# Setup of the padded conv and distance buffers moved from Pool to VectorE, with a semaphore of its own, and later placement of the expert-bias transpose and the routing-state wait

A Trainium2 kernel in raw Bass, reviewed for correctness before it was run.

## The reference

~~~python
import numpy as np
import jax
import jax.numpy as jnp
def _softmax(x, axis=-1):
    return jax.nn.softmax(x, axis=axis)
def _gelu(x):
    return jax.nn.gelu(x, approximate=True)
def _silu(x):
    return jax.nn.silu(x)
def _sigmoid(x):
    return jax.nn.sigmoid(x)
def _layernorm(x, axis=-1, eps=1e-05):
    m = jnp.mean(x, axis=axis, keepdims=True)
    v = jnp.var(x, axis=axis, keepdims=True)
    return (x - m) / jnp.sqrt(v + eps)
def _scatter_add(tgt, idx, src, axis=0):
    return tgt.at[idx].add(src)
def _segment_sum(src, seg, n):
    return jax.ops.segment_sum(src, seg, n)
kernel_name = 'mk_adj_ffn_d1_adj_r2_ab33bd'
def setup_inputs(seed: int=0):
    np.random.seed(seed)
    _w = jnp.asarray
    def _rec_inputs():
        import jax
        import jax.numpy as jnp
        _gk = jax.random.key(seed)
        x = 7.22e-05 + 1 * jax.random.normal(jax.random.fold_in(_gk, 1), (128, 128, 128), jnp.float32)
        _a = jax.random.bernoulli(jax.random.fold_in(_gk, 2), 0.0625, (128, 128, 128))
        _a = jnp.logical_or(_a, jnp.swapaxes(_a, -1, -2))
        _a = jnp.logical_or(_a, jnp.eye(128, dtype=bool))
        _af = _a.astype(jnp.float32)
        adj = _af
        return (x, adj)
    x, adj = _rec_inputs()
    def _L0_gnn_setup():
        import jax, jax.numpy as jnp
        import numpy as np
        from jax import lax
        DIM = 128
        EPS = 1e-05
        def _bn(h, g, b, m, v):
            scale = g / jnp.sqrt(v + EPS)
            return h * scale[None, :, None] + (b - m * scale)[None, :, None]
        def _conv1d(h, w, pad):
            return lax.conv_general_dilated(h, w, window_strides=(1,), padding=[(pad, pad)], dimension_numbers=('NCH', 'OIH', 'NCH'))
        key = jax.random.key(seed)
        ks = jax.random.split(key, 16)
        bs, n, d = (16, 1024, DIM)
        s = 0.05
        return {'x': jax.random.normal(ks[0], (bs, n, d), jnp.float32), 'mask': jnp.ones((bs, n, n), jnp.float32), 'w_se': jax.random.normal(ks[1], (3, d), jnp.float32) * s, 'b_se': jnp.zeros((3,), jnp.float32), 'conv1_w': jax.random.normal(ks[2], (d, d, 1), jnp.float32) * s, 'bn1_g': jnp.ones((d,), jnp.float32), 'bn1_b': jnp.zeros((d,), jnp.float32), 'bn1_m': jnp.zeros((d,), jnp.float32), 'bn1_v': jnp.ones((d,), jnp.float32), 'conv2_w': jax.random.normal(ks[3], (d, d, 17), jnp.float32) * s, 'bn2_g': jnp.ones((d,), jnp.float32), 'bn2_b': jnp.zeros((d,), jnp.float32), 'bn2_m': jnp.zeros((d,), jnp.float32), 'bn2_v': jnp.ones((d,), jnp.float32), 'w_msg': jax.random.normal(ks[4], (d, d), jnp.float32) * s, 'b_msg': jnp.zeros((d,), jnp.float32), 'w_ih': jax.random.normal(ks[5], (3 * d, 2 * d), jnp.float32) * s, 'b_ih': jnp.zeros((3 * d,), jnp.float32), 'w_hh': jax.random.normal(ks[6], (3 * d, d), jnp.float32) * s, 'b_hh': jnp.zeros((3 * d,), jnp.float32)}
    _L0_gnn_all = _L0_gnn_setup()
    _L0_gnn_in = {k: v for k, v in _L0_gnn_all.items() if k in ('w_se', 'b_se', 'conv1_w', 'bn1_g', 'bn1_b', 'bn1_m', 'bn1_v', 'conv2_w', 'bn2_g', 'bn2_b', 'bn2_m', 'bn2_v', 'w_msg', 'b_msg', 'w_ih', 'b_ih', 'w_hh', 'b_hh')}
    del _L0_gnn_all
    def _L0_ffn_setup():
        import jax, jax.numpy as jnp
        import numpy as np
        B, K, D = (256, 16, 128)
        E = 32
        H = int(D * 0.25)
        key = jax.random.key(seed)
        ks = jax.random.split(key, 7)
        d_rs = D ** (-0.5)
        h_rs = H ** (-0.5)
        x = jax.random.normal(ks[0], (B, K, D), dtype=jnp.float32)
        router_w = jax.random.uniform(ks[1], (E, D), jnp.float32, -d_rs, d_rs)
        router_b = jax.random.uniform(ks[2], (E,), jnp.float32, -d_rs, d_rs)
        W1 = jax.random.uniform(ks[3], (E, D, H), jnp.float32, -h_rs, h_rs)
        b1 = jax.random.uniform(ks[4], (E, H), jnp.float32, -h_rs, h_rs)
        W2 = jax.random.uniform(ks[5], (E, H, D), jnp.float32, -d_rs, d_rs)
        b2 = jax.random.uniform(ks[6], (E, D), jnp.float32, -d_rs, d_rs)
        return {'x': x, 'router_w': router_w, 'router_b': router_b, 'W1': W1, 'b1': b1, 'W2': W2, 'b2': b2}
    _L0_ffn_all = _L0_ffn_setup()
    _L0_ffn_in = {k: v for k, v in _L0_ffn_all.items() if k in ('router_w', 'router_b', 'W1', 'b1', 'W2', 'b2')}
    del _L0_ffn_all
    return {'x': x, 'adj': adj, 'L0_gnn_w_se': _L0_gnn_in['w_se'], 'L0_gnn_b_se': _L0_gnn_in['b_se'], 'L0_gnn_conv1_w': _L0_gnn_in['conv1_w'], 'L0_gnn_bn1_g': _L0_gnn_in['bn1_g'], 'L0_gnn_bn1_b': _L0_gnn_in['bn1_b'], 'L0_gnn_bn1_m': _L0_gnn_in['bn1_m'], 'L0_gnn_bn1_v': _L0_gnn_in['bn1_v'], 'L0_gnn_conv2_w': _L0_gnn_in['conv2_w'], 'L0_gnn_bn2_g': _L0_gnn_in['bn2_g'], 'L0_gnn_bn2_b': _L0_gnn_in['bn2_b'], 'L0_gnn_bn2_m': _L0_gnn_in['bn2_m'], 'L0_gnn_bn2_v': _L0_gnn_in['bn2_v'], 'L0_gnn_w_msg': _L0_gnn_in['w_msg'], 'L0_gnn_b_msg': _L0_gnn_in['b_msg'], 'L0_gnn_w_ih': _L0_gnn_in['w_ih'], 'L0_gnn_b_ih': _L0_gnn_in['b_ih'], 'L0_gnn_w_hh': _L0_gnn_in['w_hh'], 'L0_gnn_b_hh': _L0_gnn_in['b_hh'], 'L0_ffn_router_w': _L0_ffn_in['router_w'], 'L0_ffn_router_b': _L0_ffn_in['router_b'], 'L0_ffn_W1': _L0_ffn_in['W1'], 'L0_ffn_b1': _L0_ffn_in['b1'], 'L0_ffn_W2': _L0_ffn_in['W2'], 'L0_ffn_b2': _L0_ffn_in['b2']}
def reference(x, adj, L0_gnn_w_se, L0_gnn_b_se, L0_gnn_conv1_w, L0_gnn_bn1_g, L0_gnn_bn1_b, L0_gnn_bn1_m, L0_gnn_bn1_v, L0_gnn_conv2_w, L0_gnn_bn2_g, L0_gnn_bn2_b, L0_gnn_bn2_m, L0_gnn_bn2_v, L0_gnn_w_msg, L0_gnn_b_msg, L0_gnn_w_ih, L0_gnn_b_ih, L0_gnn_w_hh, L0_gnn_b_hh, L0_ffn_router_w, L0_ffn_router_b, L0_ffn_W1, L0_ffn_b1, L0_ffn_W2, L0_ffn_b2):
    import jax
    import jax.numpy as jnp
    def _L0_gnn_ref(x, mask, w_se, b_se, conv1_w, bn1_g, bn1_b, bn1_m, bn1_v, conv2_w, bn2_g, bn2_b, bn2_m, bn2_v, w_msg, b_msg, w_ih, b_ih, w_hh, b_hh):
        import jax, jax.numpy as jnp
        import numpy as np
        from jax import lax
        DIM = 128
        EPS = 1e-05
        def _bn(h, g, b, m, v):
            scale = g / jnp.sqrt(v + EPS)
            return h * scale[None, :, None] + (b - m * scale)[None, :, None]
        def _conv1d(h, w, pad):
            return lax.conv_general_dilated(h, w, window_strides=(1,), padding=[(pad, pad)], dimension_numbers=('NCH', 'OIH', 'NCH'))
        d = x.shape[-1]
        xc = jnp.transpose(x, (0, 2, 1))
        h = _bn(_conv1d(xc, conv1_w, 0), bn1_g, bn1_b, bn1_m, bn1_v)
        h = jax.nn.relu(h)
        h = _bn(_conv1d(h, conv2_w, 8), bn2_g, bn2_b, bn2_m, bn2_v)
        x_conv = jnp.transpose(jax.nn.relu(h + xc), (0, 2, 1))
        s = x @ w_se.T + b_se
        sq = jnp.sum(s * s, axis=-1)
        dist = sq[:, :, None] + sq[:, None, :] - 2.0 * jnp.einsum('bnd,bmd->bnm', s, s)
        A = jnp.exp(-dist) * mask
        msg = jax.nn.relu(x @ w_msg.T + b_msg)
        x_nmp = jnp.einsum('bnm,bmd->bnd', A, msg)
        x_in = jnp.concatenate([x_conv, x_nmp], axis=-1)
        gi = x_in @ w_ih.T + b_ih
        gh = x @ w_hh.T + b_hh
        gi_r, gi_z, gi_n = (gi[..., :d], gi[..., d:2 * d], gi[..., 2 * d:])
        gh_r, gh_z, gh_n = (gh[..., :d], gh[..., d:2 * d], gh[..., 2 * d:])
        r = jax.nn.sigmoid(gi_r + gh_r)
        z = jax.nn.sigmoid(gi_z + gh_z)
        nn_ = jnp.tanh(gi_n + r * gh_n)
        return (1.0 - z) * nn_ + z * x
    def _L0_ffn_ref(x, router_w, router_b, W1, b1, W2, b2):
        import jax, jax.numpy as jnp
        import numpy as np
        B, K, D = (256, 16, 128)
        E = 32
        H = int(D * 0.25)
        xf = x.reshape(-1, D)
        logits = xf @ router_w.T + router_b
        idx = jnp.argmax(logits, axis=-1)
        w1t = jnp.take(W1, idx, axis=0)
        h = jnp.einsum('nd,ndh->nh', xf, w1t) + jnp.take(b1, idx, axis=0)
        h = jax.nn.relu(h)
        w2t = jnp.take(W2, idx, axis=0)
        out = jnp.einsum('nh,nhd->nd', h, w2t) + jnp.take(b2, idx, axis=0)
        out = jax.nn.relu(out)
        return out.reshape(x.shape)
    x = x + _L0_gnn_ref(_layernorm(x, axis=-1), adj, L0_gnn_w_se, L0_gnn_b_se, L0_gnn_conv1_w, L0_gnn_bn1_g, L0_gnn_bn1_b, L0_gnn_bn1_m, L0_gnn_bn1_v, L0_gnn_conv2_w, L0_gnn_bn2_g, L0_gnn_bn2_b, L0_gnn_bn2_m, L0_gnn_bn2_v, L0_gnn_w_msg, L0_gnn_b_msg, L0_gnn_w_ih, L0_gnn_b_ih, L0_gnn_w_hh, L0_gnn_b_hh)
    x = x + _L0_ffn_ref(_layernorm(x, axis=-1), L0_ffn_router_w, L0_ffn_router_b, L0_ffn_W1, L0_ffn_b1, L0_ffn_W2, L0_ffn_b2)
    return x
_drawn_inputs = setup_inputs
def setup_inputs(seed=0):
    import zlib
    import numpy as np
    out = dict(_drawn_inputs(seed))
    spreads = {'L0_gnn_b_se': (0.0, 0.8),
     'L0_gnn_bn1_g': (1.0, 0.578),
     'L0_gnn_bn1_b': (0.0, 0.346),
     'L0_gnn_bn1_m': (0.0, 0.322),
     'L0_gnn_bn1_v': (1.0, 0.6),
     'L0_gnn_bn2_g': (1.0, 0.2),
     'L0_gnn_bn2_b': (0.0, 0.45),
     'L0_gnn_bn2_m': (0.0, 0.44),
     'L0_gnn_bn2_v': (1.0, 0.6),
     'L0_gnn_b_msg': (0.0, 0.1),
     'L0_gnn_b_ih': (0.0, 0.1),
     'L0_gnn_b_hh': (0.0, 0.281)}
    factors = {'L0_ffn_b1': 6.365}
    for name, (base, spread) in spreads.items():
        noise = np.random.default_rng([zlib.crc32(name.encode()), seed]).standard_normal(out[name].shape)
        drawn = base * np.exp(spread * noise) if base else spread * noise
        out[name] = jnp.asarray(drawn.astype(out[name].dtype))
    for name, factor in factors.items():
        out[name] = (out[name] * factor).astype(out[name].dtype)
    return out
~~~

## The kernel before

This version passed the check below.

Parts that the change does not touch are left out, as marked.

~~~python
from contextlib import ExitStack
import numpy as np
import concourse.bass as bass
from concourse import mybir
GRAPHS, NODES, D = 128, 128, 128
TAPS = 17
PAD = TAPS // 2
EXPERTS, HID = 32, 32
EPS = 1e-5
QG = 4
QUADS = GRAPHS // QG
TOK = QG * NODES
PADDED = NODES + 2 * PAD
TOKENS = GRAPHS * NODES
TILE = 128
TILES = (TOKENS + EXPERTS * (TILE - 1)) // TILE
TILES += -TILES % 8
FILLS = 16
R_X, R_N, R_ID, ROW = 0, D, 2 * D, 2 * D + 4
NO_TOKEN = 1 << 20
TG = 4
GROUPS = TILES // TG
LOOP_FIRST, LOOP_LAST = 4, 29
BN_VECTORS, BIASES, SMALL_ONES = 8, 6, 5
BANKS = (5, 6, 7, 4, 2, 3, 0, 1)
W_CONV2, W_CONV1 = 0, TAPS
W_IH_CONV = TAPS + 1
W_IH_NMP = W_IH_CONV + 3
W_HH = W_IH_NMP + 3
W_MSG = W_HH + 3
W_SMALL = W_MSG + 1
ROUTER_COL = W_SMALL * 128
SE_COL = ROUTER_COL + EXPERTS
SE_ROWS = 67
WT_COLS = SE_COL + SE_ROWS
class Step:
    def __init__(self, n, it=None):
        self.n, self.it, self.par, self.lap = n, it, n % 2, n % self.every
    def __add__(self, k):
        return type(self)(self.n + k, self.it)
    def exists(self):
        return self.it is not None or 0 <= self.n < self.count
    def index(self):
        return self.n if self.it is None else self.every * self.it + self.n
    def events(self):
        return self.n + 1 if self.it is None else self.every * self.it + (self.n + 1)
    def loads(self):
        n = self.n // self.every + 1
        return 16 * n if self.it is None else 16 * self.it + 16 * n
class Quad(Step):
    count, every = QUADS, 2
class Group(Step):
    count, every = GROUPS, 4
def wait_quad(eng, sem, q):
    if q.n >= 0:
        eng.wait_ge(sem, q.events())
def pass_quad(eng, sem, q, passed):
    if q.n >= 0:
        eng.wait_ge(sem, q.events())
        eng.sem_inc(passed, 1)
def wait_dma(eng, sems, q):
    if q.n >= 0:
        eng.wait_ge(sems[q.lap], q.loads())
def run_steps(eng, step):
    for n in range(-1, LOOP_FIRST):
        step(Quad(n))
    with eng.Fori(0, (LOOP_LAST - LOOP_FIRST + 1) // 2) as it:
        for k in range(2):
            step(Quad(LOOP_FIRST + k, it))
    for n in range(LOOP_LAST + 1, QUADS + 2):
        step(Quad(n))
def run_groups(eng, step):
    for n in range(4):
        step(Group(n))
    with eng.Fori(0, GROUPS // 4 - 1) as it:
        for k in range(4):
            step(Group(4 + k, it))
    for n in range(GROUPS, GROUPS + 2):
        step(Group(n))
def program(nc, a, out):
    f32, f32r, bf16 = mybir.dt.float32, mybir.dt.float32r, mybir.dt.bfloat16
    i32, u32 = mybir.dt.int32, mybir.dt.uint32
    ALU, ACT, AX = mybir.AluOpType, mybir.ActivationFunctionType, mybir.AxisListType
    ctx = ExitStack()
    def sb(name, shape, dt=f32):
        return ctx.enter_context(nc.sbuf_tensor(name, shape, dt))
    def sem(name):
        return ctx.enter_context(nc.semaphore(name))
    def sems(name, n):
        return [sem(f"{name}{i}") for i in range(n)]
    with ctx:
        x_v = a["x"].rearrange("(q g) t d -> q t g d", g=QG)
        adj_v = a["adj"].rearrange("(q g) t d -> q t g d", g=QG)
        out_rows = out.rearrange("b t d -> (b t) d")
        sorted_rows = nc.dram_tensor("sorted_rows", [TILES * TILE, ROW], f32).ap()
# ... lines 96 to 98 left out
        wmsg = sb("wmsg", [128, 128])
        w1b1 = sb("w1b1", [128, EXPERTS, HID + 1])
        b1_nat, b1_turned = sb("b1_nat", [EXPERTS, HID]), sb("b1_turned", [HID, EXPERTS])
        w2b2 = sb("w2b2", [HID + 1, EXPERTS * D])
        bmsg_parts = sb("bmsg_parts", [65, 128], bf16)
        ones_bf = sb("ones_bf", [128, 128], bf16)
# ... lines 105 to 122 left out
        h1 = sb("h1", [128, 2, TOK])
        h1_hi = sb("h1_hi", [128, 2, QG, PADDED], f32r)
        h1_lo = sb("h1_lo", [128, 2, QG, PADDED], f32r)
        dist_l = sb("dist_l", [SE_ROWS, 2, TOK])
        dist_r = sb("dist_r", [SE_ROWS, 2, TOK])
        msg = sb("msg", [128, 2, TOK])
        att = sb("att", [128, 2, TOK])
# ... lines 130 to 157 left out
        SHIFT = EXPERTS // 2
# ... lines 159 to 168 left out
        HALVES = -(-TILES // 128)
        tile_start = sb("tile_start", [128, HALVES])
        has_tile = sb("has_tile", [128, HALVES, EXPERTS])
        tile_cmp = sb("tile_cmp", [128, HALVES, EXPERTS])
        tile_e = sb("tile_e", [128, HALVES])
        tile_expert = sb("tile_expert", [1, HALVES * 128], i32)
        rows_in = row
        ids = sb("ids", [128, 4, TG], i32)
        t_ynT = xnT
        t_w1 = sb("t_w1", [128, 2, TG, HID + 1])
        t_hid = sb("t_hid", [HID + 1, 2, TOK])
        t_out = xn
        flat = work[:, :, :].rearrange("p a n -> p (a n)")
        c2_raw = flat[:, 0:2176]
        ih_raw = flat[:, 2176:2944]
        hh_raw = flat[:, 2944:3328]
        c1_raw = flat[:, 3328:3456]
        msg_raw = flat[:, 3456:3584]
        rout_raw = flat[0:EXPERTS, 3584:3712]
        se_raw = flat[0:SE_ROWS, 3712:3840]
        bm_raw = flat[0:65, 3840:3968]
        bm_rest = flat[0:65, 3968:4096]
        fill_row = sb("fill_row", [128, ROW])[:, :]
        bm_p = sb("bm_p", [65, 128], bf16)
        ints = sb("ints", [128, EXPERTS], i32)
        bank = [ctx.enter_context(nc.psum_tensor(f"bank{i}", [128, TOK], f32)) for i in range(8)]
        x_loaded, adj_loaded, scattered = sems("x_loaded", 2), sems("adj_loaded", 2), sems("scattered", 2)
        w_loaded, bn_loaded, b_loaded, bm_loaded, v_loaded, e_loaded, filled = (sem(n) for n in (
            "w_loaded", "bn_loaded", "b_loaded", "bm_loaded", "v_loaded", "e_loaded", "filled"))
        pool_setup, bn_pow, bn_vec, bn_scaled, dve_setup, state_zero, bmsg_ok, b1_placed = (sem(n) for n in (
            "pool_setup", "bn_pow", "bn_vec", "bn_scaled", "dve_setup", "state_zero", "bmsg_ok", "b1_placed"))
        zeroed, template, w_turned, w_hi, w_lo = (sem(n) for n in (
            "zeroed", "template", "w_turned", "w_hi_done", "w_lo_done"))
        (ln1_stats, ln1_mv, ln1_nv, ln1_rstd, xn_ready, x_kept, xnT_done, xnT_full, xnT_hi_ok, xnT_lo_ok,
         adjT_done, adjT_ok, conv1_done, h1_full, h1_hi_ok, h1_lo_ok, se_done, se_sq, se_l, msg_done,
         msg_ok, dist_done, exp_ok, att_ok, nmp_done, nmp_hi_ok, nmp_lo_ok, conv2_done, xc_t, xc_hi_ok,
         xc_lo_ok, gate_n_h, gate_r, gate_z, gate_n_i, gh_ok, tr_ok, tz_ok, rgh_ok, w_ok, n_ok, gru_d,
         gru_e, gru_f, gruT_done, x2_ok, ln2_stats, ln2_mv, ln2_nv, ln2_rstd, yn_ready, ynT_done,
         yn_hi_ok, yn_lo_ok, router_done, logitT_ok, logit_done, am_max, am_eq, am_rank, am_first,
         onehot_ok, counted, ranks_kept, slots_ok) = (
            sem(n) for n in """ln1_stats ln1_mv ln1_nv ln1_rstd xn_ready x_kept xnT_done xnT_full
            xnT_hi_ok xnT_lo_ok adjT_done adjT_ok conv1_done h1_full h1_hi_ok h1_lo_ok se_done se_sq
            se_l msg_done msg_ok dist_done exp_ok att_ok nmp_done nmp_hi_ok nmp_lo_ok conv2_done xc_t
            xc_hi_ok xc_lo_ok gate_n_h gate_r gate_z gate_n_i gh_ok tr_ok tz_ok rgh_ok w_ok n_ok gru_d
            gru_e gru_f gruT_done x2_ok ln2_stats ln2_mv ln2_nv ln2_rstd yn_ready ynT_done yn_hi_ok
            yn_lo_ok router_done logitT_ok logit_done am_max am_eq am_rank am_first onehot_ok
            counted ranks_kept slots_ok""".split())
        ROUTE_STEPS = 16
        route = sems("route", ROUTE_STEPS)
        table_sum, table_row, table_ok = sem("table_sum"), sem("table_row"), sem("table_ok")
        rows_loaded, t_scattered = sems("rows_loaded", 4), sems("t_scattered", 4)
        (t_turned, t_ynT_ok, t_w1_ok, t_hid_done, t_hid_ok, t_out_done, t_out_ok) = (
            sem(n) for n in "t_turned t_ynT_ok t_w1_ok t_hid_done t_hid_ok t_out_done t_out_ok".split())
        dve_passed, pool_passed, pe_passed = sem("dve_passed"), sem("pool_passed"), sem("pe_passed")
        def f(ap):
            return ap.bitcast(f32)
        def by_graph(ap):
            return ap.rearrange("p (g n) -> p g n", g=QG)
        def over_graphs(ap):
# ... lines 228 to 239 left out
        def _(sp):
# ... lines 241 to 253 left out
            sp.dma_start(rout_raw, a["L0_ffn_router_w"]).then_inc(w_loaded, 16)
            sp.wait_ge(zeroed, 1)
            for r in (0, 32, 64):
                sp.dma_start(se_raw[r:r + 3, :], a["L0_gnn_w_se"]).then_inc(w_loaded, 16)
# ... lines 258 to 277 left out
        def _(pool):
            done_ops = [0]
            def link(ins):
                done_ops[0] += 1
                ins.then_inc(pool_setup, 1)
                pool.wait_ge(pool_setup, done_ops[0])
            def rstd_and_normalize(q, k, nv, rstd_ok, src, dst, done):
                p = q.par
# ... lines 286 to 289 left out
                for g in range(QG):
                    last = pool.tensor_scalar(dst[:, p, g, :], src[:, p, g, :], negm[:, k + p, g:g + 1],
                                              rstd[:, k + p, g:g + 1], ALU.add, ALU.mult)
                last.then_inc(done, 1)
            link(pool.memset(se_raw, 0.0))
            link(pool.memset(bm_raw, 0.0))
            pool.sem_inc(zeroed, 1)
            for r in (0, 32, 64):
                pool.dma_start(bm_raw[r:r + 1, :], a["L0_gnn_b_msg"].rearrange("(o p) -> o p", o=1)
                               ).then_inc(bm_loaded, 16)
            link(pool.memset(ident[:], 0.0))
            link(pool.affine_select(out=ident[:], in_=ident[:], compare_op=ALU.not_equal, fill=1.0, base=0,
                                    pattern=[[-1, 128]], channel_multiplier=1))
            link(pool.memset(minus_half[:], -0.5))
            link(pool.memset(ones_bf[:], 1.0))
            rstd_and_normalize(Quad(0), 0, ln1_nv, ln1_rstd, x_nat, xn, xn_ready)
            pool.wait_ge(bn_vec, 1)
            link(pool.tensor_tensor(vec[:, V_V1:V_V1 + 1], vec[:, V_V1:V_V1 + 1], minus_half[:, 0:1], ALU.pow))
            pool.tensor_tensor(vec[:, V_V2:V_V2 + 1], vec[:, V_V2:V_V2 + 1], minus_half[:, 0:1], ALU.pow
                               ).then_inc(bn_pow, 1)
            pool.wait_ge(bn_pow, 1)
            for r in (0, 32, 64):
                pool.dma_start(bse[r:r + 3, :], a["L0_gnn_b_se"].rearrange("(p o) -> p o", o=1)
                               ).then_inc(v_loaded, 16)
            pool.dma_start(brout[:], a["L0_ffn_router_b"].rearrange("(p o) -> p o", o=1)).then_inc(v_loaded, 16)
            pool.dma_start(b1_nat[:], a["L0_ffn_b1"]).then_inc(v_loaded, 16)
            link(pool.memset(w1b1[:].rearrange("p e h -> p (e h)"), 0.0))
            pool.sem_inc(zeroed, 1)
            link(pool.memset(f(h1_hi[:]).rearrange("p a g n -> p (a g n)"), 0.0))
            link(pool.memset(f(h1_lo[:]).rearrange("p a g n -> p (a g n)"), 0.0))
            link(pool.memset(dist_l[:], 0.0))
            link(pool.memset(dist_r[:], 0.0))
            link(pool.memset(dist_l[32:35, :, :], -0.5))
            link(pool.memset(dist_r[64:67, :, :], -0.5))
            link(pool.affine_select(out=earlier[:], in_=ones_bf[:], compare_op=ALU.is_gt, fill=0.0, base=0,
                                    pattern=[[1, 128]], channel_multiplier=-1))
            for dst, pattern, base, per_row in ((rank[:], [[-1, EXPERTS]], EXPERTS, 0),
                                                (expert_no[:], [[1, EXPERTS]], 0, 0),
                                                (bounds[:], [[TILE, TOK // TILE]], 0, 0),
                                                (token[:], [[NODES, QG]], -TOK, 1),
                                                (tile_start[:], [[128 * TILE, HALVES]], 0, TILE)):
                part = ints[:, 0:dst.shape[1]]
                link(pool.iota(part, pattern=pattern, base=base, channel_multiplier=per_row))
                link(pool.tensor_copy(dst, part))
            for state in (free, end, opened, has_tile, run):
                link(pool.memset(state[:], 0.0))
            link(pool.memset(row[:, 0:2, :, R_ID:ROW], 0.0))
            link(pool.memset(t_hid[HID:HID + 1, :, :], 1.0))
            pool.sem_inc(state_zero, 1)
            def step(q):
                front, back, old = q + 1, q + (-1), q + (-2)
                p = front.par
                if front.exists() and q.exists():
                    wait_quad(pool, xnT_done, front + (-2))
                    rstd_and_normalize(front, 0, ln1_nv, ln1_rstd, x_nat, xn, xn_ready)
                if back.exists():
                    rstd_and_normalize(back, 2, ln2_nv, ln2_rstd, row[:, :, :, R_X:R_X + D],
                                       row[:, :, :, R_N:R_N + D], yn_ready)
                if front.exists():
                    wait_quad(pool, xnT_hi_ok, front)
                    pool.tensor_tensor(xnT_lo[:, p, :], xnT[:, p, :], f(xnT_hi[:, p, :]), ALU.subtract
                                       ).then_inc(xnT_lo_ok, 1)
                if old.exists():
                    if old.n == 0 and old.it is None:
                        pool.wait_ge(filled, 16 * FILLS)
                    pass_quad(pool, slots_ok, old, pool_passed)
                    for g in range(QG):
                        pool.indirect_dma_start(
                            out=sorted_rows[:, :],
                            out_offset=bass.IndirectOffsetOnAxis(ap=slot[:, old.par, g:g + 1].bitcast(u32), axis=0),
                            in_=row[:, old.par, g, :], in_offset=None, bounds_check=TILES * TILE - 1,
                            oob_is_err=False).then_inc(scattered[old.par], 16)
                if front.exists():
                    wait_quad(pool, h1_hi_ok, front)
                    pool.tensor_tensor(h1_lo[:, p, :, PAD:PAD + NODES], by_graph(h1[:, p, :]),
                                       f(h1_hi[:, p, :, PAD:PAD + NODES]), ALU.subtract).then_inc(h1_lo_ok, 1)
                if q.exists():
                    wait_quad(pool, n_ok, q)
# ... lines 368 to 376 left out
            def step(n):
                done = n + (-2)
                if done.exists():
                    pass_quad(pool, t_out_ok, done, pool_passed)
                    for t in range(TG):
                        pool.indirect_dma_start(
                            out=out_rows[:, :],
                            out_offset=bass.IndirectOffsetOnAxis(
                                ap=ids[:, done.lap, t:t + 1].bitcast(u32), axis=0),
                            in_=t_out[:, done.par, t, :], in_offset=None, bounds_check=TOKENS - 1,
                            oob_is_err=False).then_inc(t_scattered[done.lap], 16)
            run_groups(pool, step)
            for lap in range(4):
                pool.wait_ge(t_scattered[lap], 16 * TG * GROUPS // 4)
        @block.scalar
        def _(act):
            for col, name in ((V_V1, "bn1_v"), (V_V2, "bn2_v"), (V_G1, "bn1_g"), (V_G2, "bn2_g"),
                              (V_B1, "bn1_b"), (V_M1, "bn1_m"), (V_B2, "bn2_b"), (V_M2, "bn2_m")):
                act.dma_start(vec[:, col:col + 1], a["L0_gnn_" + name].rearrange("(p o) -> p o", o=1)
                              ).then_inc(bn_loaded, 16)
            for col, name in ((V_IHR, "b_ih"), (V_HHR, "b_hh")):
                for g in range(3):
                    act.dma_start(vec[:, col + g:col + g + 1],
                                  a["L0_gnn_" + name][g * 128:g * 128 + 128].rearrange("(p o) -> p o", o=1)
                                  ).then_inc(b_loaded, 16)
            for n, g in enumerate(BANKS):
                act.wait_ge(w_turned, n + 1)
                lo, hi = g * 512, min(g * 512 + 512, WT_COLS)
                if g == W_MSG // 4:
                    k = (W_MSG % 4) * 128
                    act.activation(wmsg[:], bank[g][:, k:k + 128], ACT.Copy)
                act.activation(wt_hi[:, lo:hi], bank[g][:, 0:hi - lo], ACT.Copy).then_inc(w_hi, 1)
            act.wait_ge(v_loaded, 16 * SMALL_ONES)
            act.wait_ge(bn_vec, 2)
            act.wait_ge(state_zero, 1)
            act.wait_ge(template, 1)
            def fill(parts):
                per = TILES // FILLS
                for n in parts:
                    act.dma_start(sorted_rows[n * per * TILE:(n + 1) * per * TILE, :]
                                  .rearrange("(t p) c -> p t c", p=TILE),
                                  fill_row.rearrange("p (o c) -> p o c", o=1).to_broadcast([128, per, ROW])
                                  ).then_inc(filled, 16)
            def step(q):
                front, back = q + 1, q + (-1)
                if q.it is None and 0 <= q.n < 2:
                    fill(range(q.n * FILLS // 2, (q.n + 1) * FILLS // 2))
                if q.it is None and q.n == 2:
                    act.wait_ge(b1_placed, 1)
                    act.dma_start(w1b1[:, :, 0:HID], a["L0_ffn_W1"].rearrange("e d h -> d e h")).then_inc(e_loaded, 16)
                    act.dma_start(w2b2[0:HID, :].rearrange("p (e d) -> p e d", e=EXPERTS),
                                  a["L0_ffn_W2"].rearrange("e h d -> h e d")).then_inc(e_loaded, 16)
                    act.dma_start(w2b2[HID:HID + 1, :], a["L0_ffn_b2"].rearrange("(o e) d -> o (e d)", o=1)
                                  ).then_inc(e_loaded, 16)
                if q.exists():
                    wait_quad(act, nmp_done, q)
                    wait_quad(act, gate_n_i, q + (-2))
                    act.activation(nmp_hi[:, q.par, :], bank[2][:], ACT.Copy).then_inc(nmp_hi_ok, 1)
                if front.exists():
                    p = front.par
                    wait_dma(act, x_loaded, front)
                    wait_quad(act, x2_ok, front + (-2))
                    act.activation(x_keep[:, p, :, :], x_nat[:, p, :, :], ACT.Copy).then_inc(x_kept, 1)
# ... lines 440 to 458 left out
                if front.exists():
# ... lines 460 to 464 left out
                    wait_quad(act, dist_done, front + (-2))
                    act.activation(dist_r[0:3, p, :], bank[3][0:3, :], ACT.Identity, bias=bse[0:3, :])
                    act.activation(dist_r[32:35, p, :], bank[3][32:35, :], ACT.Square, bias=bse[32:35, :])
                    act.activation(dist_l[64:67, p, :], bank[3][64:67, :], ACT.Square, bias=bse[64:67, :]
                                   ).then_inc(se_sq, 1)
                if back.exists():
# ... lines 471 to 494 left out
            def step(n):
# ... lines 496 to 500 left out
                if before.exists():
# ... lines 502 to 504 left out
                    for t in range(TG):
                        cols = slice(t * 128, t * 128 + 128)
                        last = act.activation(t_hid[0:HID, p, cols], bank[2 + p][0:HID, cols], ACT.Relu,
                                              bias=t_w1[0:HID, p, t, HID:HID + 1])
                    last.then_inc(t_hid_ok, 1)
            run_groups(act, step)
        @block.vector
        def _(dve):
            chain = [0]
            def link(ins):
                chain[0] += 1
                ins.then_inc(dve_setup, 1)
                dve.wait_ge(dve_setup, chain[0])
            def layer_stats(q, k, src, stats_ok, mv_ok, nv_ok):
                p = q.par
                for g in range(QG):
                    last = dve.bn_stats(stats[:, p, g, :], src[:, p, g, :])
                last.then_inc(stats_ok, 1)
                pass_quad(dve, stats_ok, q, dve_passed)
                for g in range(QG):
                    last = dve.bn_aggr(mv[:, p, g, :], stats[:, p, g, :])
                last.then_inc(mv_ok, 1)
                wait_quad(dve, mv_ok, q)
                dve.tensor_scalar(negm[:, k + p, :], mv[:, p, :, 0], -1.0, None, ALU.mult)
                dve.tensor_scalar(veps[:, k + p, :], mv[:, p, :, 1], EPS, None, ALU.add).then_inc(nv_ok, 1)
            link(dve.memset(fill_row, 0.0))
            link(dve.memset(fill_row[:, R_ID:R_ID + 1].bitcast(i32), NO_TOKEN))
            dve.sem_inc(template, 1)
            wait_dma(dve, x_loaded, Quad(0))
            layer_stats(Quad(0), 0, x_nat, ln1_stats, ln1_mv, ln1_nv)
            dve.wait_ge(bn_loaded, 16 * BN_VECTORS)
            dve.tensor_scalar(vec[:, V_V1:V_V1 + 1], vec[:, V_V1:V_V1 + 1], EPS, None, ALU.add)
            dve.tensor_scalar(vec[:, V_V2:V_V2 + 1], vec[:, V_V2:V_V2 + 1], EPS, None, ALU.add).then_inc(bn_vec, 1)
            dve.wait_ge(bn_pow, 1)
            for s, g, v, m, b, t in ((V_S1, V_G1, V_V1, V_M1, V_B1, V_T1), (V_S2, V_G2, V_V2, V_M2, V_B2, V_T2)):
                link(dve.tensor_tensor(vec[:, s:s + 1], vec[:, g:g + 1], vec[:, v:v + 1], ALU.mult))
                link(dve.tensor_tensor(vec[:, t:t + 1], vec[:, m:m + 1], vec[:, s:s + 1], ALU.mult))
                link(dve.tensor_tensor(vec[:, t:t + 1], vec[:, b:b + 1], vec[:, t:t + 1], ALU.subtract))
            dve.wait_ge(w_loaded, 16 * 9)
            dve.tensor_scalar(c1_raw, c1_raw, vec[:, V_S1:V_S1 + 1], None, ALU.mult)
            dve.tensor_scalar(c2_raw, c2_raw, vec[:, V_S2:V_S2 + 1], None, ALU.mult).then_inc(bn_scaled, 1)
            dve.wait_ge(b_loaded, 16 * BIASES)
            link(dve.tensor_tensor(vec[:, V_HR:V_HR + 2], vec[:, V_IHR:V_IHR + 2], vec[:, V_HHR:V_HHR + 2], ALU.add))
            dve.tensor_scalar(vec[:, V_HR:V_HR + 2], vec[:, V_HR:V_HR + 2], 0.5, None, ALU.mult)
            dve.tensor_scalar(vec[:, V_HN:V_HN + 1], vec[:, V_HHN:V_HHN + 1], 0.5, None, ALU.mult
                              ).then_inc(bn_vec, 1)
            link(dve.memset(bmsg_parts[:], 0.0))
            dve.wait_ge(bm_loaded, 16 * 3)
            src = bm_raw
            for k, r in enumerate((0, 32, 64)):
                link(dve.tensor_copy(bm_p[:], src))
                link(dve.tensor_copy(bmsg_parts[r:r + 1], bm_p[r:r + 1]))
                if k < 2:
                    link(dve.tensor_tensor(bm_rest, src, bm_p[:], ALU.subtract))
                    src = bm_rest
            dve.sem_inc(bmsg_ok, 1)
            for n, g in enumerate(BANKS):
                dve.wait_ge(w_hi, n + 1)
                lo, hi = g * 512, min(g * 512 + 512, WT_COLS)
                dve.tensor_tensor(wt_lo[:, lo:hi], bank[g][:, 0:hi - lo], f(wt_hi[:, lo:hi]), ALU.subtract
                                  ).then_inc(w_lo, 1)
            dve.wait_ge(v_loaded, 16 * SMALL_ONES)
            link(dve.transpose(b1_turned[:], b1_nat[:]))
            dve.wait_ge(zeroed, 2)
            link(dve.tensor_copy(w1b1[0:HID, :, HID], b1_turned[:]))
            dve.sem_inc(b1_placed, 1)
            dve.wait_ge(state_zero, 1)
            def then(q, k, ins):
                ins.then_inc(route[k], 1)
                wait_quad(dve, route[k], q)
            counts = ranked_counts[:, QG * EXPERTS:(QG + 1) * EXPERTS]
            ranks = by_graph(ranked_counts[:, 0:QG * EXPERTS])
            def open_tiles(q):
                wait_quad(dve, counted, q)
                dve.tensor_copy(ranked_counts[:], bank[1][:, 0:(QG + 1) * EXPERTS]).then_inc(ranks_kept, 1)
                wait_quad(dve, ranks_kept, q)
                then(q, 0, dve.tensor_tensor(over[:], counts, free[:], ALU.subtract))
                dve.tensor_scalar(opens[:], over[:], 0.0, None, ALU.is_gt)
                then(q, 1, dve.tensor_tensor(past[:], over_graphs(over[:]), bounds[:].rearrange(
                    "p (g o) -> p g o", o=1).to_broadcast([128, TOK // TILE, EXPERTS]), ALU.is_gt))
                dve.tensor_tensor(in_open[:], ranks, over_graphs(free[:]), ALU.is_lt)
                then(q, 2, dve.tensor_reduce(new_base[:], past[:].rearrange("p k e -> p e k"), AX.X, ALU.add))
                dve.tensor_scalar(news[:], new_base[:], float(TILE), None, ALU.mult)
                then(q, 3, dve.tensor_scalar(run[:, 0, SHIFT:], new_base[:], float(TILE), None, ALU.mult))
                at = 0
                for k in range(5):
                    then(q, 4 + k, dve.tensor_tensor(run[:, 1 - at, SHIFT:], run[:, at, SHIFT:],
                                                     run[:, at, SHIFT - (1 << k):SHIFT + EXPERTS - (1 << k)],
                                                     ALU.add))
                    at = 1 - at
                then(q, 9, dve.tensor_scalar(new_end[:], run[:, at, SHIFT:], opened[:], None, ALU.add))
            def give_slots(q):
                dve.tensor_copy(opened[:], new_end[:, EXPERTS - 1:EXPERTS])
                dve.tensor_tensor(run[:, 0, SHIFT:], new_end[:], end[:], ALU.subtract)
                then(q, 10, dve.tensor_tensor(new_base[:], new_end[:], news[:], ALU.subtract))
                dve.tensor_tensor(off_new[:], new_base[:], free[:], ALU.subtract)
                dve.tensor_tensor(off_open[:], end[:], new_base[:], ALU.subtract)
                for h in range(HALVES):
                    last = dve.tensor_scalar(tile_cmp[:, h, :], new_base[:], tile_start[:, h:h + 1], None,
                                             ALU.is_le)
                then(q, 11, last)
                dve.tensor_tensor(in_open[:], in_open[:], over_graphs(off_open[:]), ALU.mult)
                dve.tensor_tensor(slot_e[:], ranks, over_graphs(off_new[:]), ALU.add)
                dve.tensor_tensor(run[:, 0, SHIFT:], run[:, 0, SHIFT:], opens[:], ALU.mult)
                dve.tensor_tensor(free[:], news[:], over[:], ALU.subtract)
                dve.tensor_scalar(token[:], token[:], float(TOK), None, ALU.add)
                for h in range(HALVES):
                    last = dve.scalar_tensor_tensor(out=tile_cmp[:, h, :], in0=new_end[:],
                                                    scalar=tile_start[:, h:h + 1], in1=tile_cmp[:, h, :],
                                                    op0=ALU.is_gt, op1=ALU.mult)
                then(q, 12, last)
                dve.tensor_tensor(slot_e[:], slot_e[:], in_open[:], ALU.add)
                dve.tensor_tensor(end[:], end[:], run[:, 0, SHIFT:], ALU.add)
                wait_scatter(dve, q + (-2))
                dve.tensor_copy(row[:, q.par, :, R_ID].bitcast(i32), token[:])
                then(q, 13, dve.tensor_tensor(has_tile[:], has_tile[:], tile_cmp[:], ALU.add))
                then(q, 14, dve.tensor_tensor(slot_e[:], slot_e[:], onehot[:], ALU.mult))
                then(q, 15, dve.tensor_reduce(slot_f[:], slot_e[:], AX.X, ALU.add))
                dve.tensor_copy(slot[:, q.par, :], slot_f[:]).then_inc(slots_ok, 1)
            def step(q):
                ahead, front, back, old = q + 2, q + 1, q + (-1), q + (-2)
                if old.exists():
                    open_tiles(old)
                if back.exists():
                    wait_quad(dve, gruT_done, back)
                    wait_scatter(dve, back + (-2))
                    dve.tensor_tensor(row[:, back.par, :, R_X:R_X + D], by_graph(bank[3][:]),
                                      x_keep[:, back.par, :, :], ALU.add).then_inc(x2_ok, 1)
                if q.exists():
                    wait_quad(dve, nmp_hi_ok, q)
                    dve.tensor_tensor(nmp_lo[:, q.par, :], bank[2][:], f(nmp_hi[:, q.par, :]),
                                      ALU.subtract).then_inc(nmp_lo_ok, 1)
                if back.exists():
                    wait_quad(dve, x2_ok, back)
                    layer_stats(back, 2, row[:, :, :, R_X:R_X + D], ln2_stats, ln2_mv, ln2_nv)
                if old.exists():
                    give_slots(old)
                if q.exists():
                    wait_quad(dve, conv2_done, q)
                    dve.scalar_tensor_tensor(out=work[:, T_, :], in0=bank[0][:], scalar=vec[:, V_T2:V_T2 + 1],
                                             in1=xnT[:, q.par, :], op0=ALU.add, op1=ALU.add).then_inc(xc_t, 1)
                if front.exists():
                    p = front.par
                    wait_quad(dve, xnT_full, front)
                    wait_quad(dve, gate_n_i, front + (-2))
                    dve.tensor_copy(xnT_hi[:, p, :], xnT[:, p, :]).then_inc(xnT_hi_ok, 1)
                if q.exists():
                    wait_quad(dve, xc_hi_ok, q)
                    dve.scalar_tensor_tensor(out=xc_lo[:, q.par, :], in0=work[:, T_, :], scalar=0.0,
                                             in1=f(xc_hi[:, q.par, :]), op0=ALU.max, op1=ALU.subtract
# ... lines 655 to 661 left out
                if front.exists():
                    wait_quad(dve, h1_full, front)
                    wait_quad(dve, conv2_done, front + (-2))
                    dve.tensor_copy(h1_hi[:, p, :, PAD:PAD + NODES], by_graph(h1[:, p, :])).then_inc(h1_hi_ok, 1)
                    wait_quad(dve, se_sq, front)
                    dve.tensor_copy(dist_l[0:3, p, :], dist_r[0:3, p, :]).then_inc(se_l, 1)
                if q.exists():
                    wait_quad(dve, tr_ok, q)
# ... lines 670 to 710 left out
            def step(n):
                done = n + (-2)
                if n.exists():
# ... lines 714 to 716 left out
                    for t, e in enumerate(experts):
                        last = dve.tensor_copy(t_w1[:, p, t, :],
                                               w1b1[:, bass.ds(e, 1), :].rearrange("p o h -> p (o h)"))
                    last.then_inc(t_w1_ok, 1)
                if done.exists():
# ... lines 722 to 730 left out
        def _(pe):
            def raw(i):
# ... lines 733 to 742 left out
                return msg_raw
            pe.wait_ge(pool_setup, 6)
            pe.wait_ge(w_loaded, 16 * 9)
            for g in BANKS:
# ... lines 747 to 750 left out
                else:
                    if g == W_CONV1 // 4:
                        pe.wait_ge(bn_scaled, 1)
                    for k in range(4):
                        last = pe.transpose(bank[g][:, k * 128:k * 128 + 128], raw(4 * g + k), ident[:])
# ... lines 756 to 768 left out
            def conv2(q, taps):
                for k in taps:
                    last = block_of(W_CONV2 + k, bank[0][:], h1_hi[:, q.par, :, k:k + NODES],
                                    h1_lo[:, q.par, :, k:k + NODES], k == 0, k == TAPS - 1)
                return last
            def step(q):
                front, back, old = q + 1, q + (-1), q + (-2)
                if q.n == 0 and q.it is None:
                    pe.wait_ge(w_lo, 8)
                if q.exists():
# ... lines 779 to 782 left out
                if old.exists():
                    if old.n == 0 and old.it is None:
                        pe.wait_ge(state_zero, 1)
                    wait_quad(pe, onehot_ok, old)
                    ranks = bank[1][:, 0:QG * EXPERTS]
# ... lines 788 to 865 left out
                if front.exists():
# ... lines 867 to 869 left out
                    for g in range(QG):
                        cols = slice(g * 128, g * 128 + 128)
                        last = pe.matmul(bank[2][:, cols], dist_l[:, p, cols], dist_r[:, p, cols],
                                         start=True, stop=True)
                    last.then_inc(dist_done, 1)
                    if front.n == 0 and front.it is None:
                        pe.wait_ge(bmsg_ok, 1)
                    for g in range(QG):
                        pe.matmul(bank[3][:, g * 128:g * 128 + 128], ones_bf[0:65, :], bmsg_parts[:],
# ... lines 879 to 891 left out
            def step(n):
# ... lines 893 to 897 left out
                if before.exists():
# ... lines 899 to 902 left out
                    for t in range(TG):
                        cols = slice(t * 128, t * 128 + 128)
                        last = pe.matmul(bank[2 + p][0:HID, cols], t_w1[:, p, t, 0:HID], t_ynT[:, p, cols],
                                         start=True, stop=True)
                    last.then_inc(t_hid_done, 1)
# ... lines 908 to 918 left out
def kernel(**inputs):
# ... lines 920 to 923 left out
    for name, value in inputs.items():
        value = np.ascontiguousarray(value)
        arrays[f"in_{name}"] = value
        args[name] = nc.dram_tensor(f"in_{name}", value.shape, mybir.dt.from_np(value.dtype),
                                    kind="ExternalInput").ap()
    out = nc.dram_tensor("out", (GRAPHS, NODES, D), mybir.dt.float32, kind="ExternalOutput").ap()
# ... lines 930 to 933 left out
~~~

## The change

The change shortens the prologue before the quad pipeline starts. VectorE, which has slack while weights load, now zeroes `h1_hi`, `h1_lo`, `dist_l` and `dist_r` and writes their -0.5 rows, and ScalarE waits on a new semaphore `padded` instead of on all of Pool's setup. The transposed expert bias `b1` is placed at the start of VectorE's step 1, just ahead of ScalarE's step 2, which loads the expert weights. VectorE waits for Pool's routing state only at step 2, where routing of quad 0 begins.

~~~diff
--- before.py
+++ after.py
@@ -194,10 +194,10 @@
         bank = [ctx.enter_context(nc.psum_tensor(f"bank{i}", [128, TOK], f32)) for i in range(8)]
         x_loaded, adj_loaded, scattered = sems("x_loaded", 2), sems("adj_loaded", 2), sems("scattered", 2)
         w_loaded, bn_loaded, b_loaded, bm_loaded, v_loaded, e_loaded, filled = (sem(n) for n in (
             "w_loaded", "bn_loaded", "b_loaded", "bm_loaded", "v_loaded", "e_loaded", "filled"))
-        pool_setup, bn_pow, bn_vec, bn_scaled, dve_setup, state_zero, bmsg_ok, b1_placed = (sem(n) for n in (
-            "pool_setup", "bn_pow", "bn_vec", "bn_scaled", "dve_setup", "state_zero", "bmsg_ok", "b1_placed"))
+        pool_setup, bn_pow, bn_vec, bn_scaled, dve_setup, state_zero, bmsg_ok, b1_placed, padded = (sem(n) for n in (
+            "pool_setup", "bn_pow", "bn_vec", "bn_scaled", "dve_setup", "state_zero", "bmsg_ok", "b1_placed", "padded"))
         zeroed, template, w_turned, w_hi, w_lo = (sem(n) for n in (
             "zeroed", "template", "w_turned", "w_hi_done", "w_lo_done"))
         (ln1_stats, ln1_mv, ln1_nv, ln1_rstd, xn_ready, x_kept, xnT_done, xnT_full, xnT_hi_ok, xnT_lo_ok,
          adjT_done, adjT_ok, conv1_done, h1_full, h1_hi_ok, h1_lo_ok, se_done, se_sq, se_l, msg_done,
@@ -314,14 +314,8 @@
             pool.dma_start(brout[:], a["L0_ffn_router_b"].rearrange("(p o) -> p o", o=1)).then_inc(v_loaded, 16)
             pool.dma_start(b1_nat[:], a["L0_ffn_b1"]).then_inc(v_loaded, 16)
             link(pool.memset(w1b1[:].rearrange("p e h -> p (e h)"), 0.0))
             pool.sem_inc(zeroed, 1)
-            link(pool.memset(f(h1_hi[:]).rearrange("p a g n -> p (a g n)"), 0.0))
-            link(pool.memset(f(h1_lo[:]).rearrange("p a g n -> p (a g n)"), 0.0))
-            link(pool.memset(dist_l[:], 0.0))
-            link(pool.memset(dist_r[:], 0.0))
-            link(pool.memset(dist_l[32:35, :, :], -0.5))
-            link(pool.memset(dist_r[64:67, :, :], -0.5))
             link(pool.affine_select(out=earlier[:], in_=ones_bf[:], compare_op=ALU.is_gt, fill=0.0, base=0,
                                     pattern=[[1, 128]], channel_multiplier=-1))
             for dst, pattern, base, per_row in ((rank[:], [[-1, EXPERTS]], EXPERTS, 0),
                                                 (expert_no[:], [[1, EXPERTS]], 0, 0),
@@ -407,9 +401,9 @@
                     act.activation(wmsg[:], bank[g][:, k:k + 128], ACT.Copy)
                 act.activation(wt_hi[:, lo:hi], bank[g][:, 0:hi - lo], ACT.Copy).then_inc(w_hi, 1)
             act.wait_ge(v_loaded, 16 * SMALL_ONES)
             act.wait_ge(bn_vec, 2)
-            act.wait_ge(state_zero, 1)
+            act.wait_ge(padded, 1)
             act.wait_ge(template, 1)
             def fill(parts):
                 per = TILES // FILLS
                 for n in parts:
@@ -531,8 +525,15 @@
             link(dve.memset(fill_row[:, R_ID:R_ID + 1].bitcast(i32), NO_TOKEN))
             dve.sem_inc(template, 1)
             wait_dma(dve, x_loaded, Quad(0))
             layer_stats(Quad(0), 0, x_nat, ln1_stats, ln1_mv, ln1_nv)
+            link(dve.memset(f(h1_hi[:]).rearrange("p a g n -> p (a g n)"), 0.0))
+            link(dve.memset(f(h1_lo[:]).rearrange("p a g n -> p (a g n)"), 0.0))
+            link(dve.memset(dist_l[:], 0.0))
+            link(dve.memset(dist_r[:], 0.0))
+            link(dve.memset(dist_l[32:35, :, :], -0.5))
+            link(dve.memset(dist_r[64:67, :, :], -0.5))
+            dve.sem_inc(padded, 1)
             dve.wait_ge(bn_loaded, 16 * BN_VECTORS)
             dve.tensor_scalar(vec[:, V_V1:V_V1 + 1], vec[:, V_V1:V_V1 + 1], EPS, None, ALU.add)
             dve.tensor_scalar(vec[:, V_V2:V_V2 + 1], vec[:, V_V2:V_V2 + 1], EPS, None, ALU.add).then_inc(bn_vec, 1)
             dve.wait_ge(bn_pow, 1)
@@ -562,14 +563,8 @@
                 dve.wait_ge(w_hi, n + 1)
                 lo, hi = g * 512, min(g * 512 + 512, WT_COLS)
                 dve.tensor_tensor(wt_lo[:, lo:hi], bank[g][:, 0:hi - lo], f(wt_hi[:, lo:hi]), ALU.subtract
                                   ).then_inc(w_lo, 1)
-            dve.wait_ge(v_loaded, 16 * SMALL_ONES)
-            link(dve.transpose(b1_turned[:], b1_nat[:]))
-            dve.wait_ge(zeroed, 2)
-            link(dve.tensor_copy(w1b1[0:HID, :, HID], b1_turned[:]))
-            dve.sem_inc(b1_placed, 1)
-            dve.wait_ge(state_zero, 1)
             def then(q, k, ins):
                 ins.then_inc(route[k], 1)
                 wait_quad(dve, route[k], q)
             counts = ranked_counts[:, QG * EXPERTS:(QG + 1) * EXPERTS]
@@ -622,8 +617,16 @@
                 then(q, 15, dve.tensor_reduce(slot_f[:], slot_e[:], AX.X, ALU.add))
                 dve.tensor_copy(slot[:, q.par, :], slot_f[:]).then_inc(slots_ok, 1)
             def step(q):
                 ahead, front, back, old = q + 2, q + 1, q + (-1), q + (-2)
+                if q.n == 1 and q.it is None:
+                    dve.wait_ge(v_loaded, 16 * SMALL_ONES)
+                    link(dve.transpose(b1_turned[:], b1_nat[:]))
+                    dve.wait_ge(zeroed, 2)
+                    link(dve.tensor_copy(w1b1[0:HID, :, HID], b1_turned[:]))
+                    dve.sem_inc(b1_placed, 1)
+                if q.n == 2 and q.it is None:
+                    dve.wait_ge(state_zero, 1)
                 if old.exists():
                     open_tiles(old)
                 if back.exists():
                     wait_quad(dve, gruT_done, back)
~~~

## The check

The check is the build for the chip, then a run in the instruction-level simulator with its race detector on. The run must end, and the outputs must be finite and agree with the reference within bounds. The ways it can end:

A. it passes
B. a data race: two accesses to the same memory (SBUF, PSUM or DRAM) that nothing orders, a PSUM bank conflict among them
C. a semaphore race: a wait that different increments can meet, or an increment or clear that is not ordered with a wait and can change what the wait sees
D. deadlock or hang: instructions wait on each other for ever, whether the build finds the cycle, the simulator stops, or the run times out
E. NaN or inf turns up in an output or on the way
F. wrong values: finite, but they differ from the reference by more than the check allows
G. a read of memory that was never written or still holds another tile's data, or an access out of bounds
H. the build refuses the kernel: no space, an operand or instruction that the hardware rules do not allow, or a check of the builder such as low-precision accumulation
I. the chip stops the program with an error

## The review, before the run

**h1_hi.** VectorE now writes both the zeros and the data. Each memset goes through `link`, which waits for its own completion, so `dve.tensor_copy(h1_hi[:, p, :, PAD:PAD + NODES], ...)` follows it. PE and Pool come after `h1_hi_ok`. Safe.

**h1_lo.** VectorE zeroes it and Pool fills the middle. Pool's subtract follows `wait_quad(pool, h1_hi_ok, front)`, and that increment comes after the memsets in VectorE's order. PE gets the pads through `h1_lo_ok`, which carries the same history. Both parities are cleared at once: 2 x 4 x 144 = 1152 floats per partition. Safe.

**dist_l, dist_r.** The -0.5 rows are written after the linked zero memsets. ScalarE's writes to rows 0:3, 32:35 and 64:67 follow `act.wait_ge(padded, 1)`. VectorE's copy into `dist_l[0:3]` follows `se_sq`, and PE must follow `se_l` for that copy, hence also the memsets. No row group overwrites a constant row: ScalarE writes `dist_l[64:67]` and VectorE `dist_l[0:3]`, leaving `dist_l[32:35]`; `dist_r[64:67]` is never written again. Start partitions are 0, 32 and 64, as before.

**What ScalarE loses with state_zero.** Pool's setup also writes `w1b1`, `row`, `t_hid`, `rank` and the routing state.
- ScalarE's W1 load into `w1b1` waits for `b1_placed`, which VectorE raises after `zeroed` 2.
- ScalarE writes `t_hid[0:HID]`, while Pool's ones are partition HID. PE reads both, having waited for `state_zero` at old.n == 0.
- `bse` and `brout` are covered by `v_loaded`, 3 + 1 + 1 = 5 DMAs, matching SMALL_ONES.
- The `se_raw` and `bm_raw` memsets in `work` precede `zeroed` 1, hence the `se_raw` DMA, `w_loaded` and `bn_vec` 2, which ScalarE still awaits.

**What VectorE touches before step 2.** This deserves the least trust. At step 1 it writes `row[..., R_X:R_X + D]` for quad 0 and must compute `onehot`, since PE wants it at step 2. That presumably reads Pool's `rank` before the explicit `state_zero` wait.

The ordering exists by another route. In VectorE's step 0, `wait_quad(dve, conv2_done, q)` waits for conv2 of quad 0, which reads `h1_lo` of quad 0. Pool writes that in its step -1, after every linked setup instruction and after `pool.sem_inc(state_zero, 1)`. PE's wait on `h1_lo_ok` is not shown, but conv2 could not have been race-free without it. So all of step 1 follows Pool's setup. Step -1 reads only `x_nat`, its own results and ScalarE results. `free`, `end`, `token`, `run` and `tile_start` are first used for old = 0 at step 2, after the explicit wait.

**Deadlock.** ScalarE's step 2 waits for `b1_placed`, raised at the start of VectorE's step 1. VectorE's step 0 needs ScalarE results for quads 0 and 1, made no later than ScalarE's step 1. Pool reaches `zeroed` 2 and the `v_loaded` DMAs after only `ln1_nv` and `bn_vec` 1, both raised before VectorE's steps. VectorE's memsets wait for nothing beyond `x_loaded`. No cycle.

**Counts.** `padded` gets one increment and one wait at 1. `pe.wait_ge(pool_setup, 6)` still means the first six links, all before the removed ones. `dve_setup` is counted in `chain`, so the added and moved links renumber themselves. Steps 1 and 2 are unrolled: LOOP_FIRST is 4 and the guards test `q.it is None`, so nothing repeats inside `Fori`. The visible semaphores rise from 128 to 129. The Trainium skill's overview gives 256 per core.

**Build and numerics.** The memsets use the same fp32 views and values. VectorE already runs `memset` and this 32 x 32 `transpose`. The arithmetic is unchanged.

A 93%, B 2%, C 1%, D 1%, E 0.5%, F 0.5%, G 1%, H 1%, I 0%.

Forecast: A.

## The result

The version passed the check.

## Which parts matter

Each of these was run through the same check:

- the change without its part at lines 318 to 323 (from `link(pool.memset(f(h1_hi[:]).rearrange("p a g n -> p (a g n)"), 0.0))`) of the kernel before: passed the check
- the change without its part at lines 535 to 535 (from `dve.wait_ge(bn_loaded, 16 * BN_VECTORS)`) of the kernel before: deadlocked ("DeadlockException: Deadlock detected! / simulate(): machine quiescent with 12 timeline(s) still parked — deadlock: /   core 0 I-1327: parked on SemWait { wait: SyncWait { sync_type: semaphore, id: 134, ant_name: Some("xnT_full"), wait_mode: sem_ge_imm, wait_value: Some(1), wait_reg: None }, receive_overhead_ns: 7 }")
- the change without its part at lines 566 to 571 (from `dve.wait_ge(v_loaded, 16 * SMALL_ONES)`) of the kernel before: passed the check

## Why

**Pads and distance rows.** conv2 reads `h1_hi` and `h1_lo` at columns `k:k + NODES` for k from 0 to 16. It therefore reads columns 0 to 7 and 136 to 143, which only the memsets write. The distance matmul reads all 67 rows of `dist_l` and `dist_r`, most of them memset values.

Each of VectorE's six memsets goes through `link`, which waits for its own completion. The -0.5 rows follow the zeros in that order. VectorE's copies into `h1_hi` and `dist_l[0:3]` come later on the same engine. Pool's subtract into `h1_lo` waits for `h1_hi_ok`. Swapping a -0.5 memset with the zero memset of its buffer would have lost the constant row and given wrong distances (not run).

**Old Pool memsets kept.** With lines 318 to 323 kept, both engines write the four buffers, and that version passed. VectorE's memsets stand before `.then_inc(bn_vec, 1)`, and Pool's stand after `pool.wait_ge(bn_vec, 1)`, so Pool's come second with the same values. ScalarE's and VectorE's step data must still land after Pool's memsets although ScalarE no longer waits for `state_zero`. A route that fits is Pool's first `xnT_lo_ok`, which Pool raises after all its setup. The PE lines that would wait for it are not printed. The removal therefore only takes away a second, ordered write.

**The `padded` handshake.** In code order, ScalarE's `act.wait_ge(padded, 1)` stands before its `run_steps`. The only increment, `dve.sem_inc(padded, 1)`, stands on VectorE after `layer_stats(Quad(0), ...)` and before the wait on `bn_loaded`. The run without the added block has no increment, so ScalarE waits for ever before its first step.

The message names a wait on `xnT_full` for 1. `wait_quad(dve, xnT_full, front)` in VectorE's step -1 has that value, since `Quad(0).events()` is 1. The line that raises `xnT_full` is not printed. ScalarE raising it would explain why VectorE waits on a stopped ScalarE.

In the passing version ScalarE's preceding `act.wait_ge(bn_vec, 2)` already implies the memsets, because both `bn_vec` increments come later in VectorE's order. `padded` looks redundant for ordering. A version with neither the wait nor the increment was not run.

**`b1` placement.** ScalarE's step 2 waits for `b1_placed` ahead of its `nmp_hi` work. VectorE raises it at the start of step 1, after `dve.wait_ge(zeroed, 2)`, so Pool's clear of `w1b1` comes first. The W1 load writes columns `0:HID` and VectorE writes column `HID`.

Had the block been guarded by `q.n == 3`, VectorE in step 2 would wait for `nmp_hi_ok` of quad 2. ScalarE raises that only after its `b1_placed` wait, so the two would block each other (not run).

With the old block kept as well, the placement runs twice, `b1_placed` reaches 2 and the early `state_zero` wait returns. That version passed, as did the kernel before with the old block alone.

**Routing state.** In the printed lines, `free`, `end`, `token`, `run` and `tile_start` are first used for quad 0 at step 2, after the moved `dve.wait_ge(state_zero, 1)`. In step 1, VectorE's write to `row` covers columns 0 to 127, while Pool clears columns from `R_ID` = 256, so they do not meet.

**Not settled.** No run left out the memsets while still raising `padded`, so the value of the data itself was not tested. No run left out the new step block or restored ScalarE's old wait alone. Any use of `rank` in step 1 lies in lines not printed. No timing is shown.

## On a chip

The pass rests on the simulator's model of order; a run on a chip and any gain in time are not shown. On VectorE the Trainium skill's page "VectorE: DVE Perf Modes" states that consecutive instructions without a semaphore can read stale data, and in the code each moved memset waits for its own completion through `link`.

## The review in hindsight

The forecast was right. The deciding step was following the engines that lost an explicit wait: it listed much of what Pool's setup still writes and gave another route, such as `zeroed` 2 before `b1_placed` for `w1b1`, or a reason that none is needed, such as the separate partition in `t_hid`. For VectorE it went through `conv2_done` of quad 0 back to Pool's first `h1_lo_ok`. The run with the old Pool memsets kept fits that reasoning: nothing raced though ScalarE had dropped `state_zero`. The deadlock without the added block agrees with its count of one increment against one wait.

Two statements hold but could be tighter. The review listed VectorE's step 1 write to `row` under the least trusted place, yet `R_X:R_X + D` is columns 0 to 127 and Pool clears only from column 256, so that write needs no order with that clear. It also named `padded` as what orders ScalarE after the memsets, without saying that `act.wait_ge(bn_vec, 2)` one line earlier already does. Neither touches the conclusion.

## What to carry to other kernels

When setup work moves to another engine and a broad wait becomes a narrow one, list everything the broad wait covered and find for each item the remaining chain that orders it. Move the semaphore's increment together with the work: the run with the wait but without its only increment deadlocked, and the message named a different semaphore. A passing run with the old code left in beside the new shows that the simulator's race detector found no unordered pair between the two, but not that either is needed.
